# A change to a kernel

A Trainium2 kernel in raw Bass. Each change is traced through the code before it is run; then its result is given, and at the end why.

## The kernel

This version passes the check below. Parts that the changes do not touch are left out, as marked.

~~~python
from collections import namedtuple
from contextlib import ExitStack, contextmanager
import concourse.bass as bass
from concourse import mybir
F32, F16 = mybir.dt.float32, mybir.dt.float16
I32 = mybir.dt.int32
ALU = mybir.AluOpType
ACT = mybir.ActivationFunctionType
AX = mybir.AxisListType.X
P = 128
N = 3125
E = 100000
# ... lines 13 to 23 left out
WT = 5
# ... lines 25 to 37 left out
QUAD = 4
# ... lines 39 to 69 left out
def semaphores(nc, k, phase, names):
    held = namedtuple(phase, names)(*[nc.alloc_semaphore(f"{phase}_{n}") for n in names.split()])
# ... lines 72 to 87 left out
def load_windows(nc, k, d, eng, engine, load, keys, windows, landed):
    for at in range(0, len(windows), QUAD):
        some = windows[at:at + QUAD]
        _, starts = nc.values_load_multi_w_load_instructions(
            k.start_i[0:1, some[0]:some[-1] + 1], engines=[engine], min_val=0, max_val=STEP * EP * NS,
            skip_runtime_bounds_check_because="a start is STEP times a count of at most EP * NS samples")
# ... lines 94 to 96 left out
def build_adjacency(nc, k, d, c):
# ... lines 98 to 163 left out
    def _(sp):
# ... lines 165 to 188 left out
    def _(pool):
# ... lines 190 to 203 left out
        pool.tensor_copy(k.ident_h[:, :], k.ident[:, :]).then_inc(idents, 1)
# ... lines 205 to 207 left out
    def _(dve):
# ... lines 209 to 248 left out
        def hot(load, q):
            h, first = q % 2, (q - quads(load)[0]) * QUAD * WT
            if q >= 2:
                dve.wait_ge(counted, 2 * (q - 1))
            dve.tensor_tensor(hot_row[:, h, :, :].rearrange("p n (a b) -> p n a b", b=2),
                              rows_iota[:, :].rearrange("p (a b) -> p a b", b=2).unsqueeze(1)
                              .to_broadcast([P, QUAD * WT, P // 2, 2]),
                              unpacked[:, load % 2, 0, first:first + QUAD * WT, :].unsqueeze(2)
                              .to_broadcast([P, QUAD * WT, P // 2, 2]), ALU.is_equal).then_inc(hot_ready, 1)
            for b in range(WT - 1):
                at = first + b * QUAD
# ... lines 260 to 308 left out
    def _(pe):
# ... lines 310 to 342 left out
        def degree(p):
            pe.wait_ge(stored, p + 1)
            for i in range(2):
                at = (2 * p + i) * W
                last = nc.tensor.matmul(degree_ps[:, 0:CODES], k.ident_h[:, :], k.ADJ[:, :, at:at + W],
# ... lines 348 to 365 left out
        with pe.If(again):
# ... lines 367 to 369 left out
            with pe.Fori(0, NW) as w:
# ... lines 371 to 381 left out
                nc.tensor.matmul(degree_ps[:, 0:CODES], k.ident_h[:, :], k.ADJ[:, :, bass.ds(w * W, W)], start=False,
# ... lines 383 to 385 left out
    def _(act):
# ... lines 387 to 390 left out
        nc.scalar.activation(dst_scaled, dst, ACT.Copy, scale=HALF * NT).then_inc(scaled_ready, 1)
# ... lines 392 to 495 left out
    nc.scalar.activation(part(k, 0, g), tiles(k.H, g), ACT.Copy, scale=SCALE).then_inc(high, 1)
# ... lines 497 to 541 left out
def convolutions(nc, k, d, c, block):
# ... lines 543 to 550 left out
    def _(sp):
# ... lines 552 to 554 left out
    def _(dve):
# ... lines 556 to 627 left out
    def _(pool):
# ... lines 629 to 632 left out
    def _(act):
# ... lines 634 to 659 left out
    def _(pe):
# ... lines 661 to 669 left out
def sage(nc, k, d, c, block):
    names = "high summed emptied scaled_a agg_ready turned copied product added "
# ... lines 672 to 685 left out
    def _(sp):
# ... lines 687 to 701 left out
    def _(dve):
# ... lines 703 to 753 left out
    def _(act):
        act.wait_ge(s.bound, 1)
        nc.scalar.activation(size[:, 1:2], size[:, 0:1], ACT.Sqrt).then_inc(s.bound_root, 1)
        def copy_turned(j, v):
# ... lines 758 to 760 left out
            nc.scalar.activation(HT[:, j % 2, :], k.ps[0:C, TURNED, 0:2 * P], ACT.Copy).then_inc(v.copied, 1)
# ... lines 762 to 780 left out
    def _(pe):
        def turn(j, v):
            pe.wait_ge(v.agg_ready, j + 1)
            if j >= 1:
                pe.wait_ge(v.copied, j)
            nc.tensor.transpose(k.ps[0:C, TURNED, 0:P], A[:, j % 3, :], k.ident[:, :])
            nc.tensor.transpose(k.ps[0:C, TURNED, P:2 * P], k.H[:, j, :], k.ident[:, :]).then_inc(v.turned, 1)
        def multiply(j, v, w):
            pe.wait_ge(v.copied, j + 1)
# ... lines 790 to 813 left out
def attention_weights(nc, k, d, c, block):
    s = semaphores(nc, k, "weights", "loads turned copied")
# ... lines 816 to 819 left out
    k.weights_copied = s.copied
    k.att_weights = c.enter_context(nc.sbuf_tensor("att_weights", [C, C + 2], F32))[:, :], k.att_weights_2
    @block.sync
    def _(sp):
# ... lines 824 to 829 left out
    def _(pe):
# ... lines 831 to 835 left out
    def _(dve):
        dve.wait_ge(s.turned, 4)
        for n in range(2):
            dve.tensor_copy(k.att_weights[n][:, 0:C], turned[:, n * C:(n + 1) * C]).then_inc(s.copied, 1)
            dve.tensor_copy(k.att_weights[n][:, C:C + 2], logits[:, 2 * n:2 * n + 2]).then_inc(s.copied, 1)
# ... lines 841 to 843 left out
def prepare_attention(nc, k, d, c, block, name, layer):
    first = layer == 0
    s = semaphores(nc, k, name, "chain turned copied leaked product emptied_d emptied_a exp_ready t_ready high_ready low_ready "
# ... lines 847 to 864 left out
    def _(sp):
# ... lines 866 to 870 left out
        if first:
            sp.wait_ge(k.residual_stored, NG * 16)
    @block.vector
    def _(dve):
# ... lines 875 to 879 left out
        def scaled(g):
            dve.wait_ge(s.emptied_a, g + 1)
            dve.wait_ge(s.exp_ready, 2 * (g + 1))
            if g == 0 and first:
                dve.wait_ge(k.residual_stored, NG * 16)
            if g == 0 and first:
# ... lines 886 to 898 left out
        if first:
# ... lines 900 to 905 left out
        def leaky(g):
            dve.wait_ge(s.copied, g + 1)
            nc.vector.scalar_tensor_tensor(out=HT[:, g % 2, :], in0=HT[:, g % 2, :], scalar=0.01, in1=HT[:, g % 2, :],
                                           op0=ALU.mult, op1=ALU.max).then_inc(s.leaked, 1)
        if not first:
            leaky(0)
            leaky(1)
        for g in range(NG):
# ... lines 914 to 919 left out
            if g + 2 < NG and not first:
                leaky(g + 2)
        dve.wait_ge(s.emptied_d, NG)
        chain.later(dve.tensor_scalar(k.s3[:, :], k.a_s[:, :], -1.0, None, ALU.mult))
        chain(dve.tensor_scalar(k.s2[:, :], k.a_d[:, :], -1.0, None, ALU.mult))
        chain.later(dve.tensor_tensor(k.s2[:, :], k.s2[:, :], k.a_d[:, :], ALU.max))
        chain.later(dve.tensor_reduce(ext[:, 0:1], k.a_s[:, :], axis=AX, op=ALU.max))
        chain.later(dve.tensor_reduce(ext[:, 1:2], k.s3[:, :], axis=AX, op=ALU.max))
        largest(dve, NG - 1)
        dve.wait_ge(s.sized, NG)
        chain.later(dve.tensor_reduce(ext[:, 3:4], size[:, :], axis=AX, op=ALU.max))
        chain(dve.tensor_reduce(ext[:, 2:3], k.s2[:, :], axis=AX, op=ALU.max))
        dve.tensor_scalar(ext[:, 3:4], ext[:, 3:4], SMALL / LARGEST, None, ALU.mult).then_inc(s.extremes, 1)
        low(NG - 2)
        scaled(NG - 1)
        chain.later(dve.tensor_scalar(k.a_s5[:, :], k.a_s[:, :], STEEP, None, ALU.mult))
        dve.wait_ge(s.ex_turned, 1)
        chain(dve.tensor_reduce(ext[0:4, 4:5], k.ps[0:4, 6, 0:P], axis=AX, op=ALU.max))
        dve.tensor_scalar(ext[0:4, 5:9], k.ident[0:4, 0:4], ext[0:4, 4:5], None, ALU.mult).then_inc(s.ex_diag, 1)
        low(NG - 1)
        dve.wait_ge(s.ex_rows, 1)
        chain.later(dve.tensor_copy(ext[:, 16:18], k.ps[:, 7, 0:2]))
        chain.later(dve.tensor_scalar(ext[0:1, 9:10], k.ps[0:1, 7, 3:4], SMALL / LARGEST * SMALLEST, BIG, ALU.is_lt, ALU.mult))
        chain(dve.tensor_reduce(ext[0:1, 0:1], k.ps[0:1, 7, 0:4], axis=AX, op=ALU.max))
        chain(dve.tensor_scalar(k.wide[0:1, 0:1], ext[0:1, 0:1], ext[0:1, 9:10], SMALL, ALU.max, ALU.is_gt))
    @block.scalar
    def _(act):
        if first:
            act.preload_act_table(ACT.Exp)
        def factor(g):
            act.wait_ge(s.emptied_d, g + 1)
            for a, scale in ((0, 1.0), (1, SLOPE)):
                nc.scalar.activation(group(factors[a], g), group(k.a_s, g), ACT.Exp, scale=scale).then_inc(s.exp_ready, 1)
        def empty(g):
            act.wait_ge(s.product, g + 1)
            nc.scalar.activation(tiles(k.Hg, g)[:, :, 0:C], products(g)[:, :, 0:C], ACT.Copy).then_inc(s.emptied_a, 1)
        def high(g):
            if g == 0 and first:
                act.wait_ge(k.x_stored, 16)
            for a in range(2):
                act.wait_ge(s.t_ready, 2 * g + a + 1)
                nc.scalar.activation(tiles(features[a], g)[:, :, 0:BC], scratch[a], ACT.Copy, scale=FEATURE_SCALE).then_inc(s.high_ready, 1)
        def normalised(g, out, function, scale, shift):
            at = g * G
            while at < (g + 1) * G:
                n = min((g + 1) * G - at, G + CHUNK * BANKS - NT - at) if at < G + CHUNK * BANKS - NT else (g + 1) * G - at
                a, z = turned_at(at, n)
                last = nc.scalar.activation(out[:, (at - g * G) * P:(at - g * G + n) * P], flat(k.ps[0:C, :, :])[:, a:z],
                                            function, scale=scale, bias=shift)
                at += n
            return last
        for g in range(NG):
            if first:
                act.wait_ge(s.turned, g + 1)
            elif g == 0:
                act.wait_ge(k.affine, 1)
            if g >= 2:
                act.wait_ge(s.product, g - 1)
            if first:
                nc.scalar.activation(HT[:, g % 2, :], turned_banks(g), ACT.Copy).then_inc(s.copied, 1)
            else:
                normalised(g, HT[:, g % 2, :], ACT.Identity, k.scale, k.shift).then_inc(s.copied, 1)
            if g == 1 and not first:
                act.preload_act_table(ACT.Exp)
            if g >= 1:
                factor(g - 1)
                empty(g - 1)
            if g >= 2:
                high(g - 2)
        factor(NG - 1)
        empty(NG - 1)
        act.wait_ge(s.ad_turned, 1)
        nc.scalar.activation(HT[0:NT, 0, 0:P], k.ps[0:NT, 2, 0:P], ACT.Copy).then_inc(s.ad_copied, 1)
        nc.scalar.activation(k.in_norm[:, :], k.a_d[:, :], ACT.Exp, scale=1 - SLOPE).then_inc(s.exp_ready, 1)
        high(NG - 2)
        high(NG - 1)
    @block.tensor
    def _(pe):
        def turn(g):
            pe.wait_ge(k.h_ready, g + 1)
            if g >= 2:
                pe.wait_ge(s.copied, g - 1)
# ... lines 1002 to 1008 stand in the diff
                pe.wait_ge(s.emptied_a, g - 1)
            for t in range(G):
# ... lines 1011 to 1016 stand in the diff
            if g >= 1:
                multiply(g - 1)
        pe.wait_ge(s.emptied_d, NG)
        nc.tensor.transpose(k.ps[0:NT, 2, 0:P], k.a_d[:, :], k.ident[:, :]).then_inc(s.ad_turned, 1)
        pe.wait_ge(s.extremes, 1)
        nc.tensor.transpose(k.ps[0:4, 6, 0:P], ext[:, 0:4], k.ident[:, :]).then_inc(s.ex_turned, 1)
        pe.wait_ge(s.ex_diag, 1)
        nc.tensor.matmul(k.ps[:, 7, 0:4], k.ones[0:4, :], ext[0:4, 5:9], start=True, stop=True).then_inc(s.ex_rows, 1)
SLOPE = 0.2
NC = NT // CHUNK
REST = NT % CHUNK
MAX_STEPS, SHIFT_STEPS = NT, 5
ACC, TURN, ROWS_U, ROWS_V, OUT, OTHER_OUT = 0, 1, 2, 3, 6, 0
EXPS = (4, 5, 7)
# ... lines 1031 to 1036 stand in the diff
OWN = 3
DRAINED = (2, 2, 4, 6, 8)
TURN_FROM, MEASURE_AT, MEASURED_EARLY = 10, (18, 22), 2
HELD_BACK = 3
def turn_chunk(k, d, sp, m, first=0, end=NG):
    for a in range(first, end):
        sp.dma_start(k.ADJ[:, a * G:(a + 1) * G, m * G * P:(m + 1) * G * P],
                     d.kept_adj[a * G * P:(a + 1) * G * P, m * G * P:(m + 1) * G * P], transpose=True).then_inc(k.adj_turned[m], 16)
def turned_at(t, n=1):
    at = (NT - G + t) * P % (BANKS * 512)
    return at, at + n * P
def turn_tiles(nc, k, pe, tiles_turned, first, end):
    for t in range(first, end):
        a, z = turned_at(t)
        last = nc.tensor.transpose(flat(k.ps[0:C, :, :])[:, a:z], k.H[:, t, :], k.ident[:, :])
        if t % CHUNK == CHUNK - 1 or t == NT - 1:
            last.then_inc(tiles_turned, 1)
def measure(nc, k, dve, tiles_turned, measured, n):
    nodes = min(CHUNK * P, N - n * CHUNK * P)
    at = turned_at(n * CHUNK)[0]
    dve.wait_ge(tiles_turned, n + 1)
    dve.bn_stats(k.column_stats[:, n, :], flat(k.ps[0:C, :, :])[:, at:at + nodes]).then_inc(measured, 1)
def attend(nc, k, d, name, b, last=False):
    with ExitStack() as c:
        t = semaphores(nc, k, name, "chain step_ready over_ready under_ready used bank_done first_out both_out z_ready sum_ready "
                       "h_written row_0 row_1 vectors tiles_turned measured")
        exact_names = "chain max_ready max_turned uv_ready diag_ready rows_ready exp_ready prob_ready used out_copied out_turned small h_written"
        s = namedtuple(name + "_exact", exact_names)(*t[0:len(exact_names.split())])
        own = c.enter_context(nc.sbuf_tensor(f"{name}_masks", [P, OWN * 320], F32))
        prob, odd, out_sb = (k.loose[:, n * CW:(n + m) * CW] for n, m in ((0, 2), (2, 1), (3, 1)))
        prob = prob.rearrange("p (a q) -> p a q", a=2)
        exp_v = k.x_memory[:, 0:3 * CW].rearrange("p (a q) -> p a q", a=3)
        vectors = c.enter_context(nc.sbuf_tensor(f"{name}_vectors", [P, 3 * CHUNK + G], F32))
        peak, u, v = (vectors[:, n * CHUNK:(n + 1) * CHUNK] for n in range(3))
        rz = vectors[:, 3 * CHUNK:]
        block = c.enter_context(nc.Block())
        diag = k.spare[:, 0:2 * CW].rearrange("p (a q) -> p a q", a=2)
        def cols(ch, n):
            return slice(ch * CW, ch * CW + n * P) if isinstance(ch, int) else bass.ds(ch * CW, n * P)
        def nodes(ch, n):
            return slice(ch * CHUNK, ch * CHUNK + n) if isinstance(ch, int) else bass.ds(ch * CHUNK, n)
        def exact_vector(dve):
            chain = Chain(dve, s.chain)
            def maxima(ch, n):
                acc = (k.ps[:, ACC, 0:n * P], odd[:, 0:n * P])
                for i in range(NT):
                    counts = k.ADJ[:, i, cols(ch, n)]
                    if i < 2:
                        chain.lag(dve.tensor_scalar(acc[i], counts, k.a_unit[:, i:i + 1], None, ALU.min))
                    else:
                        chain.lag(nc.vector.scalar_tensor_tensor(out=acc[i % 2], in0=counts, scalar=k.a_unit[:, i:i + 1],
                                                                 in1=acc[i % 2], op0=ALU.min, op1=ALU.max))
                chain.all()
                dve.tensor_tensor(acc[1], acc[0], acc[1], ALU.max).then_inc(s.max_ready, 1)
            def shifts(ch, n):
                dve.wait_ge(s.max_turned, ch + 1)
                ad, pk, uu, vv = k.a_d[:, nodes(ch, n)], peak[:, 0:n], u[:, 0:n], v[:, 0:n]
                chain(dve.tensor_reduce(pk, k.ps[:, TURN, 0:n * P].rearrange("p (b q) -> p b q", q=P), axis=AX, op=ALU.max))
                chain(dve.tensor_scalar(pk, pk, k.unscale[:, 0:1], k.unscale[:, 1:2], ALU.mult, ALU.add))
                chain(dve.tensor_tensor(pk, pk, ad, ALU.add))
                chain(nc.vector.scalar_tensor_tensor(out=pk, in0=pk, scalar=SLOPE, in1=pk, op0=ALU.mult, op1=ALU.max))
                chain(dve.tensor_tensor(uu, ad, pk, ALU.subtract))
                nc.vector.scalar_tensor_tensor(out=vv, in0=ad, scalar=SLOPE, in1=pk, op0=ALU.mult,
                                               op1=ALU.subtract).then_inc(s.uv_ready, 1)
            def larger(ch, i, n):
                e = i % len(EXPS)
                dve.wait_ge(s.exp_ready, ch * NT + (i + 1))
                bank = k.ps[:, EXPS[e], 0:n * P]
                dve.tensor_tensor(bank, bank, exp_v[:, e, 0:n * P], ALU.max).then_inc(s.small, 1)
            def probabilities(ch, first, n):
                larger(ch, 0, n)
                for i in range(NT):
                    if i + 1 < NT:
                        larger(ch, i + 1, n)
                    dve.wait_ge(s.small, ch * NT + (i + 1))
                    if not first or i >= 2:
                        dve.wait_ge(s.used, ch * NT + (i - 1))
                    nc.vector.scalar_tensor_tensor(out=prob[:, i % 2, 0:n * P], in0=k.ps[:, EXPS[i % len(EXPS)], 0:n * P],
                                                   scalar=BIG, in1=k.ADJ[:, i, cols(ch, n)], op0=ALU.min,
                                                   op1=ALU.mult).then_inc(s.prob_ready, 1)
# ... lines 1117 to 1167 left out
        def exact_scalar(act):
            def exponentials(ch, first, n):
                act.wait_ge(s.rows_ready, ch + 1)
                for i in range(NT):
# ... lines 1172 to 1174 left out
                    elif not first:
# ... lines 1176 to 1185 left out
        def exact_tensor(pe):
            def turn_maxima(ch, first, n):
                pe.wait_ge(s.max_ready, ch + 1)
                if not first:
# ... lines 1190 to 1193 left out
            def rows(ch, first, n):
                pe.wait_ge(s.diag_ready, ch * 2 + 2)
                if not first:
# ... lines 1197 to 1384 left out
        def _(sp):
# ... lines 1386 to 1397 left out
        def _(dve):
# ... lines 1399 to 1404 left out
        def _(pool):
# ... lines 1406 to 1409 left out
        def _(act):
# ... lines 1411 to 1416 left out
        def _(pe):
# ... lines 1418 to 1422 left out
def graph_norm(nc, k, d, c, block, name, last):
    s = semaphores(nc, k, name, "chain var_h dev_h affine diagonals rows first raised second third fourth fifth centred squared read "
# ... lines 1425 to 1431 left out
    def _(sp):
# ... lines 1433 to 1442 left out
    def _(dve):
# ... lines 1444 to 1463 left out
        def step(n, g):
            H = tiles(k.H, g)
            if n == 0:
                dve.tensor_tensor(H, H, down(rows[:, 0:C], G), ALU.mult).then_inc(s.first, 1)
# ... lines 1468 to 1471 left out
            elif n == 2:
                dve.wait_ge(s.first, g + 1)
# ... lines 1474 to 1500 left out
    def _(act):
# ... lines 1502 to 1512 left out
    def _(pe):
# ... lines 1514 to 1516 left out
def sum_over_sources(nc, k, d, c, block):
# ... lines 1518 to 1520 left out
    def _(dve):
# ... lines 1522 to 1534 left out
    def _(pe):
# ... lines 1536 to 1554 left out
    def _(sp):
        for first, end in zip((0, *ENDS), ENDS):
            sp.wait_ge(s.final, end)
            if end < NT:
                sp.dma_start(d.out[first * P:end * P, :].rearrange("(t p) f -> p t f", p=P), k.X[:, first:end, :]).then_inc(s.stored, 16)
# ... lines 1560 to 1563 left out
def network(nc, d):
    with ExitStack() as c:
# ... lines 1566 to 1573 left out
        k.ident, k.ident_h, k.loops_h = sb("ident", [P, P], F32), sb("ident_h", [P, P], F16), sb("loops_h", [P, P], F16)
# ... lines 1575 to 1601 left out
        k.ps = c.enter_context(nc.psum_tensor("banks", [P, 8, 512], F32))
# ... lines 1603 to 1646 left out
~~~

## The check

Each version is built for the chip and then run in the instruction-level simulator with its race detector on. The run must end, and the outputs must be finite and agree with the reference within bounds. A version can fail by a data race, a semaphore race, a deadlock, NaN or inf, wrong values, a read of memory that it has not written, or a refusal by the build. The simulator fills memory that was never written with NaN and refuses most reads of bytes that still belong to an earlier tile.

## Change 1, to the kernel above

~~~diff
--- before.py
+++ after.py
@@ -1002,7 +1002,11 @@
             for t in range(G):
                 last = nc.tensor.transpose(turned_banks(g)[:, t * P:(t + 1) * P], k.H[:, g * G + t, :], k.ident[:, :])
             last.then_inc(s.turned, 1)
+        def keep_busy(times):
+            for _ in range(times):
+                nc.tensor.matmul(k.ps[:, 3, 256:256 + P], k.ident_h[:, :], k.ident_h[:, :], start=True, stop=True)
         def multiply(g):
+            keep_busy(BUSY_GROUP)
             pe.wait_ge(s.copied if first else s.leaked, g + 1)
             if g >= 2:
                 pe.wait_ge(s.emptied_d, g - 1)
@@ -1011,6 +1015,8 @@
                 last = nc.tensor.matmul(k.ps[:, 4 + g % 2, t * (C + 2):(t + 1) * (C + 2)], HT[:, g % 2, t * P:(t + 1) * P],
                                         weights, start=True, stop=True)
             last.then_inc(s.product, 1)
+        if not first:
+            keep_busy(BUSY_STATISTICS)
         for g in range(NG + 1):
             if g < NG and first:
                 turn(g)
@@ -1031,6 +1037,7 @@
 SMALL = 6.0
 LARGEST, SMALLEST = 16.0, 0.25
 FEATURE_SCALE = 8.0
+BUSY_STATISTICS, BUSY_GROUP = 60, 16
 STEEP = 1e30
 BANKS, FIRST_BANK = 8, 4
 AHEAD = 3
~~~

### Trace

1. Hunks in order.
 - `keep_busy(times)` is added to `prepare_attention`'s tensor block. Each trip is a 128x128 F16 matmul of `k.ident_h` with itself into `k.ps[:, 3, 256:384]`, with no wait and no increment.
 - `multiply(g)` now begins with `keep_busy(BUSY_GROUP)`, ahead of its wait on `s.copied` or `s.leaked`.
 - When `not first`, `keep_busy(BUSY_STATISTICS)` runs before the group loop.
 - The constants are 60 and 16.

2. Operand legality. `ident_h` is [P, P] F16 in SBUF. Contraction is 128, the output is 128 fp32 columns (512 bytes) at byte 1024 of a 2 KiB bank, and it does not cross the bank. The operands are already used as a stationary operand in `degree`. `pool.tensor_copy(k.ident_h...)` wrote them in the adjacency stage. The constants are module globals, defined before any call. Nothing here is refused.

3. Does the output overlap live bytes in bank 3? N=3125 with P=128 gives 25 tiles. The printed lines fit G=5, NG=5, CHUNK=4; the definitions themselves are left out. `turned_at(t)` = (20+t)*128 mod 4096. Tile 0 is at 2560 (bank 5), tile 11 ends at 4096, tile 12 is at 0, tile 23 is at 1408, and tile 24 is at 1536 to 1664. The last is bank 3, columns 0:128. The new output covers flat 1792:1920, so bytes are disjoint. Values are not overwritten.

4. Do the accumulate bits suffer? `start=True` clears bank 3's bits over all quadrants. Tile 24 in bank 3 is a finished transpose, and clearing bits leaves its data alone. No accumulation group in bank 3 is printed for this stage. That suspicion ends there.

5. Does another engine access bank 3 while these matmuls run? By the Trainium skill's PSUM page, a TensorE write and a ScalarE read in one bank and quadrant collide even at disjoint columns, so ordering must be by bank. Take `not first`. `normalised(4, ...)` reads tiles 20..24, flat 1024:1664: bank 2 and bank 3 columns 0:128. ScalarE waits for it with `act.wait_ge(s.product, g - 1)`, which is product >= 3, so `multiply(2)` has finished.

6. On TensorE, after `multiply(2)` comes loop trip g=4, which calls `multiply(3)`. Its first act is now 16 matmuls into bank 3, before `pe.wait_ge(s.leaked, 4)`. Product reaching 3 releases ScalarE for `normalised(4)` at about the same moment. ScalarE does have `factor(2)`, `empty(2)` and possibly `high(1)` to get through first, so the two may miss in time, but no semaphore makes ScalarE wait for these matmuls. Next, `multiply(4)`'s 16 matmuls run before its wait on `s.leaked` for 5, and that leak follows the fifth `copied`, which is `normalised(4)` itself. The wait that would order them sits after the writes. So the bank 3 read and the bank 3 writes are unordered in both directions.

7. The `first` case. `turned_banks(g)` is not printed, so its banks cannot be established. A 640-column group needs two banks. If the odd group lies in banks 2 and 3, the ScalarE copy after `turn(1)` meets `multiply(0)`'s 16 matmuls the same way. This is not needed for the finding.

8. The 60 matmuls at the start. `measure` for chunk 6 has VectorE read bank 3 columns 0:53 through `bn_stats`. Whether a block end or a wait lies between that and the new matmuls is in left-out lines. This stays open.

9. Semaphores and progress. The new matmuls increment nothing and wait on nothing, so `s.product`, `s.turned` and `s.emptied_d` keep their counts. No cycle arises. The final writes to bank 3 precede `multiply(4)`'s products on the same in-order engine. Later banks 2, 6 and 7 are not touched.

10. Weighing. Values, legality and progress hold. The bank 3 writes placed ahead of `multiply(4)`'s wait, against ScalarE's read of tile 24 in bank 3, have no ordering line. Disjoint columns do not excuse this by the bank rule. The remaining doubt is whether the detector works by bank, and the left-out sizes. The forecast is a data race of the PSUM bank kind.

Verdict before the run: it fails with a data race (chance of passing: 30 in 100).

### Result

The version failed with a data race.

~~~text
PsumBankConflict: PSUM bank conflict (core 0): Activation READ(banks) and the earlier PE WRITE(banks) both use PSUM bank 3, partitions 0-31, and nothing orders them: the earlier instruction is PE instruction #4613 and engine Activation is only synchronized with PE instructions through #4597.
Prior Instruction I-9382 :  PE Matmult out=[dt.float32@banks_set+1792:[[4096, 128], [1, 128]]] in=[dt.float16@ident_h_set:[[128, 128], [1, 128]], dt.float16@ident_h_set:[[128, 128], [1, 128]]] start_tensor_calc=True stop_tensor_calc=True tile_size=(128, 128) tile_position=(0, 0) 
Current Instruction I-9294 : ACT Activation wait:S[prep1_turned]>=2 out=[dt.float32@y_sb_set+3090:[[3922, 96], [1, 640]]] in=[dt.float32@banks_set+1024:[[4096, 96], [1, 640]], 0, 1, 0] func=ActivationFunctionType.Copy  update:S[prep1_copied]++1
~~~

## Trying a fix

Step 7 found it conditionally. Activation's `prep1_turned`>=2 read at `banks`+1024, 640 columns, is `turned_banks(1)`, reaching bank 3; PE #4613 ends `multiply(0)`'s 16 matmuls at +1792, beyond #4597. Step 6's `normalised(4)` overlap needs the same cure: a bank already released to PE.

~~~diff
--- before.py
+++ after.py
@@ -1003,13 +1003,16 @@
                 last = nc.tensor.transpose(turned_banks(g)[:, t * P:(t + 1) * P], k.H[:, g * G + t, :], k.ident[:, :])
             last.then_inc(s.turned, 1)
-        def keep_busy(times):
+        def keep_busy(bank, times):
             for _ in range(times):
-                nc.tensor.matmul(k.ps[:, 3, 256:256 + P], k.ident_h[:, :], k.ident_h[:, :], start=True, stop=True)
+                nc.tensor.matmul(k.ps[:, bank, 256:256 + P], k.ident_h[:, :], k.ident_h[:, :], start=True, stop=True)
         def multiply(g):
-            keep_busy(BUSY_GROUP)
-            pe.wait_ge(s.copied if first else s.leaked, g + 1)
             if g >= 2:
                 pe.wait_ge(s.emptied_d, g - 1)
                 pe.wait_ge(s.emptied_a, g - 1)
+            if g >= 1:
+                keep_busy(4 + g % 2, BUSY_GROUP)
+            pe.wait_ge(s.copied if first else s.leaked, g + 1)
+            if g == 0:
+                keep_busy(4, BUSY_GROUP)
             for t in range(G):
                 last = nc.tensor.matmul(k.ps[:, 4 + g % 2, t * (C + 2):(t + 1) * (C + 2)], HT[:, g % 2, t * P:(t + 1) * P],
@@ -1017,5 +1020,5 @@
             last.then_inc(s.product, 1)
         if not first:
-            keep_busy(BUSY_STATISTICS)
+            keep_busy(3, BUSY_STATISTICS)
         for g in range(NG + 1):
             if g < NG and first:
~~~

Each group's extra matmuls use its product bank. From g=2 both `emptied` waits precede them; at g=1 `multiply(0)` has already waited for the first copy or leak; at g=0 they follow that wait. The real products then overwrite them, and no count changes. The 60 statistics matmuls stay in bank 3, likely ordered by left-out lines, but a left-out reader of that bank could still race. That is the main risk. Chance of passing: 72 in 100.

The patched version passed the check.

The run shows that the 16 matmuls per group now sit in banks that TensorE may write, so the patch cures the fault; it was not run on a chip. It gives up the filling of some waits: at g=0 the matmuls stand behind the wait for the first copy or leak, and from g=2 they stand behind the two `emptied` waits, which the change had put after them. The two layers' placements were not tested apart. The 60 statistics matmuls stay in bank 3, whose ordering was guessed from left-out lines, though the check found no conflict there.

## Why change 1 failed

The deciding rule, from the Trainium skill's PSUM page, is that two engines must not access one bank and quadrant at the same time, disjoint columns included. Before the change, the printed TensorE writes near these reads kept to it: `turn(g)` waits for `s.copied` before it reuses a group's banks, and the products go to bank `4 + g % 2`, from g=2 behind the `emptied` waits.

A chip could be harmed: the skill page measures collision errors and wrong reads even at disjoint columns of one bank, when the accesses coincide.

The trace in hindsight. Step 7 holds the reported pair. It was conditional, because `turned_banks` is left out, and the message supplies the missing range. Steps 5 and 6, the main finding, describe the same fault in the other layer. They recount correctly, but the failing run stopped before it could show them. The patched version does not have that fault: its group matmuls write banks 4 and 5, and its 60 matmuls in bank 3 precede the product count that releases `normalised(4)`. The doubt whether the detector works by bank is settled: it does. Step 8 rested on left-out lines. The patched version keeps those 60 matmuls in bank 3 and passed, so the check found no conflict there, but the lines that would order them remain unseen.

To carry over. When filler matmuls are added to keep TensorE busy, check their PSUM bank and quadrants, not their columns, against every read and write by another engine that no wait orders against them, and see whether the filler stands before the wait that would order it.
